# A change to a kernel

A Trainium2 kernel in raw Bass. Each change is traced through the code before it is run; then its result is given, and at the end why.

## The inputs

From the reference program:

~~~python
kernel_name = 'mk_macaron_d2_jaxref_r8_fcd4b0'
~~~

The reference program's inputs, by name, type and shape:

~~~text
L0_attn_x: float32 [16, 256, 128]
L0_attn_Wq: float32 [256, 128]
L0_attn_bq: float32 [256]
L0_attn_Wk: float32 [256, 128]
L0_attn_bk: float32 [256]
L0_attn_Wv: float32 [128, 128]
L0_attn_bv: float32 [128]
L0_attn_Wo: float32 [128, 128]
L0_attn_bo: float32 [128]
L0_attn_head_norm_w: float32 [16, 8]
L0_attn_lq1: float32 [16, 8]
L0_attn_lk1: float32 [16, 8]
L0_attn_lq2: float32 [16, 8]
L0_attn_lk2: float32 [16, 8]
L0_ffn_router_w: float32 [8, 128]
L0_ffn_experts_bias: float32 [8]
L0_ffn_w1: float32 [8, 128, 256]
L0_ffn_w3: float32 [8, 128, 256]
L0_ffn_w2: float32 [8, 256, 128]
L0_ffn_sw1: float32 [1, 128, 256]
L0_ffn_sw3: float32 [1, 128, 256]
L0_ffn_sw2: float32 [1, 256, 128]
L1_attn_q_w: float32 [128, 128]
L1_attn_k_w: float32 [128, 128]
L1_attn_v_w: float32 [128, 128]
L1_attn_o_w: float32 [128, 128]
L1_attn_cs_w1: float32 [32, 128]
L1_attn_cs_b1: float32 [32]
L1_attn_cs_w2: float32 [16, 32]
L1_attn_cs_b2: float32 [16]
L1_attn_decay_params: float32 [16, 8]
L1_ffn_ln_gamma: float32 [128]
L1_ffn_ln_beta: float32 [128]
L1_ffn_fc1_q: int32 [128, 512]
L1_ffn_fc1_scales: float32 [1, 512]
L1_ffn_fc1_bias: float32 [512]
L1_ffn_fc2_q: int32 [512, 128]
L1_ffn_fc2_scales: float32 [4, 128]
L1_ffn_fc2_bias: float32 [128]
~~~

## The kernel

This version passes the check below. Parts that the changes do not touch are left out, as marked.

~~~python
from contextlib import ExitStack
import numpy as np
import concourse.bass as bass
from concourse import mybir
F32 = mybir.dt.float32
F32R = mybir.dt.float32r
F16 = mybir.dt.float16
BF16 = mybir.dt.bfloat16
I32 = mybir.dt.int32
ALU = mybir.AluOpType
ACT = mybir.ActivationFunctionType
AX = mybir.AxisListType
P = 128
TG = 4
GN = TG * P
LN_EPS = 1e-5
REGION = 4096 + 256
# ... lines 18 to 23 stand in the diff
        self.nc, self.ctx, self.prefix = nc, ctx, prefix
        self.sems = []
# ... lines 26 to 29 left out
    def sem(self, name):
        sem = self.nc.alloc_semaphore(f"{self.prefix}_{name}")
        self.sems.append(sem)
        return sem
    def sb(self, name, shape, dt):
        return self.ctx.enter_context(self.nc.sbuf_tensor(f"{self.prefix}_{name}", shape, dt))
# ... lines 36 to 44 left out
        self.engine, self.sem, self.per_round = engine, sem, per_round
# ... lines 46 to 57 left out
class ExpertWeights:
    def __init__(self, nc, ctx, w, tiles):
        self.w = w
        D, E = w["router_T"].shape
        NE, H = E + 1, w["w1"].shape[2]
        NC = H // P
        nm = Names(nc, ctx, "exp")
# ... lines 65 to 69 left out
        self.router_lo = nm.sb("router_lo", [P, E], F16)
        self.rbias = nm.sb("rbias", [P, E], F32)
        self.ident_h = nm.sb("ident_h", [P, P], F16)
        self.earlier = nm.sb("earlier", [P, P], F16)
# ... lines 74 to 90 stand in the diff
        sp.dma_start(self.rbias[:], w["router_bias"].broadcast_to([P, E])).then_inc(self.consts_in, 16)
        sp.dma_start(self.before[:], w["earlier"]).then_inc(self.consts_in, 16)
# ... lines 93 to 98 stand in the diff
    NE = E + 1
    H = ew.up_hi.shape[3]
    NC = H // P
    NT = x.shape[1] - TG
    NG = NT // TG
    TB = 2 * TG
    BATCHES = [(0, 1), (1, 2)] + [(g, g + 2) for g in range(2, NG, 2)]
# ... lines 106 to 112 stand in the diff
        return slice(BATCHES[b][0] * TG, BATCHES[b][1] * TG)
    def size_of(b):
# ... lines 115 to 119 left out
    with ExitStack() as ctx:
        nm = Names(nc, ctx, tag)
# ... lines 122 to 124 left out
        stats = nm.sb("stats", [P, NT, 6], F32)
        mv = nm.sb("mv", [P, NT, 2], F32)
        var = nm.sb("var", [P, NT], F32)
# ... lines 128 to 134 stand in the diff
        equal = nm.sb("equal", [P, TB, E], F32)
        count = nm.sb("count", [P, TB, E], F32)
        going = nm.sb("going", [P, TB, E], F32)
        top = nm.sb("top", [P, 2, TB], F32)
        chosen = nm.sb("chosen", [P, 2, NT, E], F32)
# ... lines 140 to 153 stand in the diff
        upto = nm.sb("upto", [P, E], F32)
        all_one = nm.sb("all_one", [P, E], F32)
# ... lines 156 to 161 left out
        end_up = nm.sb("end_up", [P, 1], I32)
        pad_rows = nm.sb("pad_rows", [P, 2], I32)
        passed = nm.sb("passed", [P, SLOTS, E], F32)
        moved = nm.sb("moved", [P, SLOTS, E], F32)
# ... lines 166 to 179 stand in the diff
        o_ps = nm.ps("o_ps", [P, 2, 512], F32)
        r_ps = o_ps[:, 1, 0:NT * E].rearrange("p (t e) -> p t e", e=E)
        c_ps = o_ps[:, 1, NT * E:NT * E + 2 * (TB + 1) * E].rearrange("p (b t e) -> p b t e", b=2, e=E)
# ... lines 183 to 195 left out
        xn_hi = nm.sem("xn_hi")
        xn_lo = nm.sem("xn_lo")
# ... lines 198 to 203 left out
        scattered = nm.sem("scattered")
        gap_ready = nm.sem("gap_ready")
# ... lines 206 to 212 stand in the diff
        gT_in_psum = nm.sem("gT_in_psum")
        gT_ready = nm.sem("gT_ready")
# ... lines 215 to 218 left out
        hi_ready = nm.sem("hi_ready")
        lo_ready = nm.sem("lo_ready")
# ... lines 221 to 227 stand in the diff
        s_u = nm.sem("s_u")
        s_act = nm.sem("s_act")
# ... lines 230 to 236 left out
        def _(sp):
# ... lines 238 to 242 left out
                sp.dma_start(down[:, 0:E], w["w2"].rearrange("e (c p) d -> p e c d", p=P)).then_inc(down_in, 16)
                sp.dma_start(down[:, E], w["sw2"][0].rearrange("(c p) d -> p c d", p=P)).then_inc(down_in, 16)
# ... lines 245 to 270 stand in the diff
                pool.wait_ge(var_ready, g + 1)
                nc.gpsimd.tensor_tensor(rstd[:, g * TG:(g + 1) * TG], var[:, g * TG:(g + 1) * TG], neghalf[:, 0:TG],
                                        ALU.pow).then_inc(rstd_ready, 1)
            def scatter(g):
                batch = next(b for b in range(NB) if BATCHES[b][0] <= g < BATCHES[b][1])
                pool.wait_ge(rows_ready, batch + 1)
                pool.wait_ge(xn_lo, g + 1)
                for t in range(g * TG, (g + 1) * TG):
# ... lines 279 to 301 stand in the diff
                rstd_of(g)
            for g in range(NG):
                if g == NG - 1:
                    pads()
                scatter(g)
# ... lines 307 to 321 stand in the diff
                a.wait_ge(up_in[e], 32)
                nc.scalar.activation(ew.up_hi[:, e], up[:, e], ACT.Copy).then_inc(up_hi_done, 1)
            def normalise(g):
                a.wait_ge(shift_ready, g + 1)
                if g >= 2:
                    a.wait_ge(xn_lo, g - 1)
                for t in range(TG):
                    n = g * TG + t
                    last = nc.scalar.activation(xn[:, g % 2, t], x[:, n], ACT.Identity, bias=shift[:, n:n + 1], scale=rstd[:, n:n + 1])
# ... lines 331 to 337 stand in the diff
            def gate_tanh():
                a.wait_ge(gap_ready, NB)
# ... lines 340 to 347 left out
            def shared_high(g):
                for c in range(NC):
                    n = g * NC + c
                    a.wait_ge(s_h, n + 1)
                    if n >= HR:
                        a.wait_ge(s_done, (n - HR) // NC + 1)
                    nc.scalar.activation(h_hi[:, n % HR], h[:, c], ACT.Copy).then_inc(s_hi, 1)
# ... lines 355 to 377 left out
            for s in range(SLOTS + 3):
# ... lines 379 to 383 left out
                if s >= 3:
# ... lines 385 to 391 stand in the diff
                    if s >= HR:
                        a.wait_ge(y_in_psum, s - HR + 1)
                    nc.scalar.activation(h_hi[:, s % HR], h[:, s % 2], ACT.Copy).then_inc(hi_ready, 1)
            gate_tanh()
        @block.vector
        def _(dve):
            step = Steps(dve, dve_own, 0)
# ... lines 399 to 410 left out
            def shift_of(g):
                dve.wait_ge(rstd_ready, g + 1)
                tiles = slice(g * TG, (g + 1) * TG)
                nc.vector.scalar_tensor_tensor(shift[:, tiles], mv[:, tiles, 0], -1.0, rstd[:, tiles], ALU.mult,
                                               ALU.mult).then_inc(shift_ready, 1)
# ... lines 416 to 422 stand in the diff
                step(nc.vector.tensor_reduce(top[:, k, 0:n], values[:, 0:n], op=ALU.max, axis=AX.X))
                step(nc.vector.tensor_tensor(equal[:, 0:n], values[:, 0:n], top[:, k, 0:n].unsqueeze(2).broadcast_to([P, n, E]), ALU.is_equal))
                step(nc.vector.tensor_tensor_scan(count[:, 0:n].rearrange(flat), going[:, 0:n].rearrange(flat), equal[:, 0:n].rearrange(flat),
                                                  0.0, ALU.mult, ALU.add))
                step(nc.vector.scalar_tensor_tensor(chosen[:, k, tiles], count[:, 0:n], 1.0, equal[:, 0:n], ALU.is_equal, ALU.mult))
            def route(b):
                n, tiles = size_of(b), tiles_of(b)
                dve.wait_ge(logits_in_psum, BATCHES[b][1])
                step(nc.vector.tensor_tensor(logits[:, 0:n], r_ps[:, tiles], ew.rbias[:].unsqueeze(1).broadcast_to([P, n, E]), ALU.add))
                first_of_equals(0, logits, b)
                step(nc.vector.scalar_tensor_tensor(rest[:, 0:n], chosen[:, 0, tiles], LAST, logits[:, 0:n], ALU.mult, ALU.add))
# ... lines 434 to 439 stand in the diff
                step(nc.vector.tensor_tensor(base[:, 0:n], c_ps[:, b % 2, 0:n], run[:].unsqueeze(1).broadcast_to([P, n, E]), ALU.add))
                nc.vector.tensor_tensor(placed[:, :, 0:n], chosen[:, :, tiles], base[:, 0:n].unsqueeze(1).broadcast_to([P, 2, n, E]), ALU.mult)
                step(nc.vector.tensor_tensor(run[:], run[:], c_ps[:, b % 2, n], ALU.add))
                with nc.allow_low_precision(reason="whole numbers below 2**24"):
                    nc.vector.tensor_reduce(rows[:, :, tiles], placed[:, :, 0:n], op=ALU.add, axis=AX.X).then_inc(rows_ready, 1)
            def make_pads():
                step(nc.vector.tensor_tensor(ends[:], run[:], ew.pad_of[:, 0:E], ALU.mult))
                step(nc.vector.tensor_reduce(end[:], ends[:], op=ALU.add, axis=AX.X))
                place, spare = ew.pad_of[:, E:E + 1], ew.pad_of[:, E + 1:E + 2]
# ... lines 449 to 457 left out
            def make_tables():
# ... lines 459 to 466 left out
                step(nc.vector.tensor_tensor_scan(upto[:], all_one[:], slots_of[:], 0.0, ALU.mult, ALU.add))
                step(nc.vector.tensor_tensor(passed[:], slot_no, upto[:].unsqueeze(1).broadcast_to([P, SLOTS, E]), ALU.is_ge))
                with nc.allow_low_precision(reason="whole numbers below 2**24"):
                    nc.vector.tensor_reduce(expert_tab[:], passed[:], op=ALU.add, axis=AX.X)
# ... lines 471 to 484 stand in the diff
                step(nc.vector.tensor_scalar(gate[:, 1, 0:NT], tgap[:], -0.25, 0.25, ALU.mult, ALU.add))
            def split_low(e, n):
                dve.wait_ge(up_hi_done, n + 1)
                nc.vector.tensor_tensor(ew.up_lo[:, e], up[:, e], ew.up_hi[:, e], ALU.subtract).then_inc(up_split, 1)
            def split_down(part):
                dve.wait_ge(down_in, 32)
                step(nc.vector.tensor_copy(ew.down_hi[:, part], down[:, part]))
                nc.vector.tensor_tensor(ew.down_lo[:, part], down[:, part], ew.down_hi[:, part], ALU.subtract).then_inc(down_split, 1)
# ... lines 493 to 500 left out
            def shared_low(g):
                for c in range(NC):
                    n = g * NC + c
                    dve.wait_ge(s_hi, n + 1)
                    if n >= HR:
                        dve.wait_ge(s_done, (n - HR) // NC + 1)
                    nc.vector.tensor_tensor(h_lo[:, n % HR], h[:, c], h_hi[:, n % HR], ALU.subtract).then_inc(s_lo, 1)
            def shared_add(g):
                dve.wait_ge(s_done, g + 1)
                xs = x[:, g * TG:(g + 1) * TG].rearrange("p t d -> p (t d)")
                nc.vector.scalar_tensor_tensor(xs, o_ps[:, 0], 0.5, xs, ALU.mult, ALU.add).then_inc(s_added, 1)
            def keep_gT(s):
                dve.wait_ge(gT_in_psum, s + 1)
# ... lines 514 to 519 stand in the diff
            nc.vector.memset(either[:], 0.0)
            if first_layer:
                nc.vector.memset(ew.ones[:], 1.0)
            statistics(0)
            statistics(1)
# ... lines 525 to 532 stand in the diff
                nc.vector.tensor_tensor(ew.router_lo[:], ew.router[:], ew.router_hi[:], ALU.subtract).then_inc(router_split, 1)
# ... lines 534 to 539 left out
            for g in range(NG + 3):
# ... lines 541 to 561 left out
                if first_layer and g == 1:
# ... lines 563 to 589 stand in the diff
                nc.vector.engine_nop().then_inc(fetch_used, 1)
        @block.tensor
        def _(pe):
            def transpose_x(g):
                pe.wait_ge(xn_lo, g + 1)
                if g >= 2:
                    pe.wait_ge(xT_ready, g - 1)
# ... lines 597 to 603 stand in the diff
                if g >= 1:
# ... lines 605 to 648 left out
            def transpose_rows(s):
                pe.wait_ge(row_in[s % XR], 16 * (s // XR + 1))
                if s >= 2:
                    pe.wait_ge(gT_ready, s - 1)
                for part in range(2):
                    for j in range(J):
                        c0 = part * SLOT + j * P
# ... lines 656 to 674 left out
            def expert_down(s):
                e = experts.pop(s)
                pe.wait_ge(lo_ready, s + 1)
                if s >= 2:
                    pe.wait_ge(y_ready, s - 1)
# ... lines 680 to 688 left out
                last.then_inc(y_in_psum, 1)
            pe.wait_ge(router_split, 1) if first_layer else None
# ... lines 691 to 722 left out
            pe.wait_ge(y_ready, SLOTS)
class LaterWeights:
    def __init__(self, nc, ctx, w):
# ... lines 726 to 728 left out
        nm = Names(nc, ctx, "later")
# ... lines 730 to 741 left out
        D, QKV = w["wqkv"].shape
# ... lines 743 to 755 left out
    def load(self, sp):
        w = self.w
        sp.dma_start(self.wqkv[:], w["wqkv"]).then_inc(self.diff_in, 16)
        sp.dma_start(self.qkv_bias[:], w["qkv_bias"].broadcast_to(self.qkv_bias.shape)).then_inc(self.diff_in, 16)
        sp.dma_start(self.diff_wo[:], w["wo_T"]).then_inc(self.diff_in, 16)
        sp.dma_start(self.wo_bias[:], w["wo_bias"].broadcast_to([P, P])).then_inc(self.diff_in, 16)
# ... lines 762 to 765 left out
        sp.dma_start(self.lam_in[:], w["lam"].unsqueeze(0).broadcast_to(self.lam_in.shape)).then_inc(self.diff_in, 16)
        sp.dma_start(self.q1[:], w["fc1_q"]).then_inc(self.ffn_in, 16)
        sp.dma_start(self.s1[:], w["fc1_scales"].broadcast_to(self.s1.shape)).then_inc(self.ffn_in, 16)
        sp.dma_start(self.q2[:], w["fc2_q"].rearrange("(c p) d -> p c d", p=P)).then_inc(self.ffn_in, 16)
        sp.dma_start(self.s2[:], w["fc2_scales"].unsqueeze(0).broadcast_to(self.s2.shape)).then_inc(self.ffn_in, 16)
        sp.dma_start(self.cols[:], w["ffn1_cols"]).then_inc(self.ffn_in, 16)
        sp.dma_start(self.bias2[:], w["fc2_bias"].broadcast_to([P, P])).then_inc(self.ffn_in, 16)
# ... lines 773 to 776 left out
        sp.dma_start(self.lin_rows[:], w["rows"]).then_inc(self.lin_in, 16)
# ... lines 778 to 783 left out
    nm = Names(nc, ctx, "deq")
# ... lines 785 to 820 left out
def quantized_ffn(nc, tag, x, ident, neghalf, made, w, out_tiles=None, stored=None):
    NC = w["hi1"].shape[1] // P
    NG = x.shape[1] // TG - 1
    with ExitStack() as ctx:
        nm = Names(nc, ctx, tag)
# ... lines 826 to 840 left out
        t_ps = nm.ps("t_ps", [P, GN], F32)
# ... lines 842 to 854 left out
        y_in_psum = nm.sem("y_in_psum")
        y_ready = nm.sem("y_ready")
# ... lines 857 to 862 left out
        def _(sp):
            if out_tiles is None:
                return
            for g in range(NG):
                sp.wait_ge(z_added, g + 1)
                tiles = slice(g * TG, (g + 1) * TG)
                sp.dma_start(out_tiles[:, tiles], x[:, tiles]).then_inc(stored, 16)
            sp.wait_ge(stored, 16 * NG)
        @block.gpsimd
        def _(pool):
# ... lines 873 to 878 left out
            def add_bias(g):
                pool.wait_ge(x_kept, g + 1)
                xs = x[:, g * TG:(g + 1) * TG]
# ... lines 882 to 895 left out
        def _(a):
            def high(g):
                a.wait_ge(hT_in_psum, g + 1)
                if g >= 2:
                    a.wait_ge(y_in_psum, (g - 1) * NC)
                nc.scalar.activation(hT_hi[:, g % 2], t_ps[:], ACT.Copy).then_inc(hT_hi_ready, 1)
            def silu(g, c):
                a.wait_ge(y_in_psum, g * NC + c + 1)
                if c == 0 and g >= 2:
                    a.wait_ge(z_ready, g - 1)
                nc.scalar.activation(y[:, g % 2, c], y_ps[:, c], ACT.Silu, bias=w["bias1"][:, c:c + 1]).then_inc(y_ready, 1)
# ... lines 907 to 923 left out
        def _(dve):
# ... lines 925 to 957 left out
            def low(g):
                dve.wait_ge(hT_hi_ready, g + 1)
                nc.vector.tensor_tensor(hT_lo[:, g % 2], t_ps[:], hT_hi[:, g % 2].bitcast(F32), ALU.subtract).then_inc(hT_ready, 1)
            def add_z(g):
                dve.wait_ge(z_ready, g + 1)
                dve.wait_ge(x_biased, g + 1)
                xs = x[:, g * TG:(g + 1) * TG].rearrange("p t d -> p (t d)")
                nc.vector.scalar_tensor_tensor(xs, z_ps[:, g % 2], 0.25, xs, ALU.mult, ALU.add).then_inc(z_added, 1)
# ... lines 966 to 990 left out
        def _(pe):
# ... lines 992 to 998 left out
            def up(g, c):
                if c == 0:
                    pe.wait_ge(hT_ready, g + 1)
                if g >= 1:
                    pe.wait_ge(y_ready, (g - 1) * NC + c + 1)
# ... lines 1004 to 1006 left out
                last.then_inc(y_in_psum, 1)
            def down(g):
                pe.wait_ge(y_ready, (g + 1) * NC)
# ... lines 1010 to 1025 left out
def diff_attention(nc, tag, x, ident, neghalf, made, later, ew):
# ... lines 1027 to 1029 left out
    S = 2 * P
    NB = (x.shape[1] - TG) // 2
# ... lines 1032 to 1036 left out
    QKV = 3 * MAPS * HD - MAPS * HD // 2
    W2 = QKV // 2
# ... lines 1039 to 1045 stand in the diff
        rope_cos, rope_sin = later.rope_cos, later.rope_sin
        wqkv_hi = nm.sb("wqkv_hi", [P, QKV], F32R)
# ... lines 1048 to 1050 left out
        ident_h = nm.sb("ident_h", [P, P], F16)
# ... lines 1052 to 1059 left out
        xn = nm.sb("xn", [P, 2, P], F32)
# ... lines 1061 to 1082 left out
        on = nm.sb("on", [P, 2, HEADS, HD], F32)
# ... lines 1084 to 1089 left out
        if ew:
            yg = nm.sb("yg", [P, 2, 2, P], F32)
        fetched = nm.sem("fetched")
        fetch_added = nm.sem("fetch_added")
# ... lines 1094 to 1134 left out
        y_in_psum = nm.sem("y_in_psum")
# ... lines 1136 to 1142 left out
        def unit(u):
# ... lines 1144 to 1148 left out
        def _(sp):
            sp.wait_ge(packs_ready, 6)
            def turn(A, B, C, D, par):
# ... lines 1152 to 1155 left out
                for half in range(2):
                    wait_apart(sp, packT_ready, A * 4 + (4 if half else 1), made)
                    if C is not None:
                        wait_apart(sp, st_ready, C * STEPS + HALF * (half + 1), made)
# ... lines 1160 to 1165 stand in the diff
        @block.gpsimd
        def _(pool):
# ... lines 1168 to 1176 left out
            nc.gpsimd.memset(v[:], 0.0).then_inc(packs_ready, 1)
            nc.gpsimd.memset(k_one[:, 0].bitcast(F32), 0.0).then_inc(packs_ready, 1)
# ... lines 1179 to 1196 stand in the diff
                        pr = prob[:, u % RING].rearrange("p (m q) -> p m q", m=n)[:, :, 0:P]
                        nc.gpsimd.affine_select(out=pr, in_=pr, compare_op=ALU.is_ge, fill=0.0, base=0,
# ... lines 1199 to 1229 left out
        def _(a):
            a.wait_ge(lam_summed, 1)
            nc.scalar.activation(lam_exp[:], lam_sum[:], ACT.Exp).then_inc(lam_exped, 1)
            def turn(A, B, C, D, par):
                for u in range(STEPS):
                    if D is not None and u == 3:
                        a.wait_ge(pv_done, (D + 1) * PAIRS)
                        a.wait_ge(o_in_psum, D * 2 + 1)
                        nc.scalar.activation(oT[:, 0], ot_ps[:, 0], ACT.Copy).then_inc(oT_copied, 1)
                    if C is not None:
# ... lines 1240 to 1243 left out
                        if u == 1:
                            a.wait_ge(qmT_in_psum, C * 2 + 2)
                            nc.scalar.activation(qmT[:, par, :, 0:P], m16[1].rearrange("p (c q) -> p c q", q=P),
                                                 ACT.Copy).then_inc(qmT_ready, 1)
                        if u == 14:
# ... lines 1249 to 1251 left out
                            nc.scalar.activation(oT[:, 0], ot_ps[:, 0], ACT.Copy).then_inc(oT_copied, 1)
                    if D is not None:
                        if u == 13:
                            a.wait_ge(onT_in_psum, D + 1)
                            nc.scalar.activation(onT[:], m_ps[:, 0, 0:S], ACT.Copy).then_inc(onT_ready, 1)
                    if A is not None:
                        if u == 3:
                            a.wait_ge(xT_in_psum, A + 1)
                            nc.scalar.activation(xT_hi[:], m_ps[:, 0, 0:S], ACT.Copy).then_inc(xT_hi_ready, 1)
                        if u == 14:
# ... lines 1262 to 1266 left out
                            for j in range(2):
                                src = rot[:, j, 0:MAPS].unsqueeze(2).broadcast_to([P, MAPS, 2, HD])
                                dst = q_pack[:, par, j].rearrange("p m (r d) -> p m r d", d=2 * HD)[:, :, :, 0:HD]
                                nc.scalar.activation(dst, src, ACT.Copy).then_inc(pack_hi, 1)
                        if u == 15:
                            if not below(A, 1):
                                a.wait_ge(packT_in_psum, A * 4)
                            for j in range(2):
                                src = rot[:, j, MAPS:].unsqueeze(2).broadcast_to([P, MAPS, 2, HD])
                                dst = k_pack[:, j, :, 0:2 * HD].rearrange("p m (r d) -> p m r d", d=HD)
                                nc.scalar.activation(dst, src, ACT.Copy).then_inc(pack_hi, 1)
                        if u == 19:
# ... lines 1279 to 1282 left out
                            nc.scalar.activation(kT[:, 0:4], m16[0].rearrange("p (c q) -> p c q", q=S),
                                                 ACT.Copy).then_inc(packT_ready, 1)
                        if u in (20, 21):
                            j = u - 20
                            a.wait_ge(packT_in_psum, A * 4 + 2 + j)
                            nc.scalar.activation(qT[:, par, :, j * P:(j + 1) * P], m16[1 - j].rearrange("p (c q) -> p c q", q=P),
                                                 ACT.Copy).then_inc(packT_ready, 1)
                    if B is not None and u == 22:
                        a.wait_ge(qmT_in_psum, B * 2 + 1)
                        nc.scalar.activation(qmT[:, 1 - par, :, P:], m16[1].rearrange("p (c q) -> p c q", q=P),
                                             ACT.Copy).then_inc(qmT_ready, 1)
                    if A is not None and u == 23:
                        a.wait_ge(packT_in_psum, A * 4 + 4)
                        nc.scalar.activation(kT[:, 4:8], m16[0].rearrange("p (c q) -> p c q", q=S),
                                             ACT.Copy).then_inc(packT_ready, 1)
            turns(a, turn)
        @block.vector
        def _(dve):
# ... lines 1301 to 1318 left out
            nc.vector.tensor_reduce(lam_sum[:], lam_in[:, 0:2], op=ALU.add, axis=AX.X).then_inc(lam_summed, 1)
# ... lines 1320 to 1326 left out
            once(nc.vector.tensor_tensor(branch[:, :, 1], lam_exp[:, 1], lam_exp[:, 0], ALU.subtract))
            nc.vector.tensor_scalar(branch[:, :, 1], branch[:, :, 1], -LAMBDA_INIT, None, ALU.add).then_inc(prepared, 1)
            nc.vector.memset(q_pack[:].bitcast(F32), 0.0).then_inc(packs_ready, 1)
# ... lines 1330 to 1341 stand in the diff
                j, m0, n = (1, 2 * u, 2) if u < 16 else (0, 4 * (u - 16), 4)
                nc.vector.tensor_reduce(q_pack[:, par, j, m0:m0 + n, 3 * HD], s_ps[:, u % 2].rearrange("p (m k) -> p m k", m=n),
                                        op=ALU.max, axis=AX.X, negate=True).then_inc(max_ready, 1)
            def weigh(b, half):
# ... lines 1346 to 1352 left out
                nc.vector.tensor_tensor(weighted[:, :, 16 * half:16 * half + 16], om[:, :, :, 0:HD],
                                        inv[:].unsqueeze(3).broadcast_to([P, 2, 16, HD]), ALU.mult).then_inc(o_weighted, 1)
# ... lines 1355 to 1363 left out
            def turn(A, B, C, D, par):
                for u in range(STEPS):
# ... lines 1366 to 1374 left out
                    if ew and A is not None:
                        if u in (9, 14) and 1 <= A < NB - 1:
                            add_fetched(A, (u - 9) // 5)
                        if u == 20 and 1 <= A < NB - 1:
                            dve.wait_ge(fetch_added, A * 4)
                    if A is not None:
# ... lines 1381 to 1388 left out
                        if u == 3:
                            dve.wait_ge(xT_hi_ready, A + 1)
                            nc.vector.tensor_tensor(xT_lo[:], m_ps[:, 0, 0:S], xT_hi[:].bitcast(F32),
                                                    ALU.subtract).then_inc(xT_ready, 1)
# ... lines 1393 to 1422 left out
                    if D is not None:
# ... lines 1424 to 1432 left out
                        if u == 15:
                            dve.wait_ge(y_in_psum, D + 1)
                            xs = x[:, bass.ds(D * 2, 2)]
# ... lines 1436 to 1445 left out
            dve.wait_ge(x_added, 2 * NB)
# ... lines 1447 to 1612 left out
def linear_attention(nc, tag, x, ident, neghalf, made, later):
# ... lines 1614 to 1616 left out
    S = 2 * P
# ... lines 1618 to 1622 left out
    with ExitStack() as ctx:
        nm = Names(nc, ctx, tag)
        w_in, c_in, wo, cs2, b1, rows = later.lin_w, later.lin_c, later.lin_wo, later.lin_cs2, later.lin_b1, later.lin_rows
# ... lines 1626 to 1638 left out
        xn = nm.sb("xn", [P, TG, P], F32)
# ... lines 1640 to 1678 left out
        y_ready = nm.sem("y_ready")
# ... lines 1680 to 1682 left out
        def pairs(engine, group):
# ... lines 1684 to 1775 left out
        def _(dve):
# ... lines 1777 to 1792 left out
            def low(g, b):
                dve.wait_ge(xT_hi_ready, g + 1)
                nc.vector.tensor_tensor(xT_lo[:, b], tkq_ps[:], xT_hi[:, b].bitcast(F32), ALU.subtract).then_inc(xT_ready, 1)
# ... lines 1796 to 1811 left out
            nc.vector.tensor_scalar(half_b2[:], rows[:, 0:1], 0.5, None, ALU.mult).then_inc(prepared, 1)
# ... lines 1813 to 1820 left out
            def scan(g, b, f):
# ... lines 1822 to 1829 left out
                if not early(g, 1) or f >= STATES:
                    dve.wait_ge(y_ready, n + 1 - STATES)
                nc.vector.tensor_tensor_scan(state[:, f % STATES], lam_ps[:, b], kv[:, f % RING],
                                             0.0, ALU.mult, ALU.add).then_inc(state_ready, 1)
            def add_out(g, b):
                dve.wait_ge(y_used, (g + 1) * NF)
                xs = x[:, bass.ds(g * TG, TG)].rearrange("p t d -> p (t d)")
                nc.vector.tensor_tensor(xs, xs, o_ps[:, b], ALU.add).then_inc(x_added, 1)
# ... lines 1838 to 1859 left out
        def _(pe):
# ... lines 1861 to 1887 left out
            def output(g, b, f):
                pe.wait_ge(y_ready, g * NF + f + 1)
# ... lines 1890 to 1920 left out
def build(nc, phases, x_d, const, ins, out_d):
    T = x_d.shape[0] * x_d.shape[1] // P
    with ExitStack() as ctx:
        nm = Names(nc, ctx, "all")
# ... lines 1925 to 1934 left out
        with nc.Block() as block:
            @block.sync
            def _(sp):
                sp.dma_start(ident[:], const["ident"]).then_inc(experts.consts_in, 16)
                for q in range(4):
                    tiles = slice(q * T // 4, (q + 1) * T // 4)
                    sp.dma_start(x[:, tiles], x_tiles[:, tiles]).then_inc(x_in[q], 16)
                    if q == 0:
                        experts.load_consts(sp)
                if "a" not in phases:
                    sp.wait_ge(experts.consts_in, experts.CONSTS)
# ... lines 1946 to 1949 left out
            def _(dve):
                nc.vector.memset(neghalf[:], -0.5)
                nc.vector.memset(x[:, T:], 0.0).then_inc(made, 1)
# ... lines 1953 to 1967 left out
        else:
            with nc.Block() as block:
                @block.sync
                def _(sp):
                    sp.dma_start(out_tiles, x[:, 0:T]).then_inc(stored, 16)
                    sp.wait_ge(stored, 16)
_NAMES = ['L0_attn_x', 'L0_attn_Wq', 'L0_attn_bq', 'L0_attn_Wk', 'L0_attn_bk', 'L0_attn_Wv', 'L0_attn_bv', 'L0_attn_Wo', 'L0_attn_bo', 'L0_attn_head_norm_w', 'L0_attn_lq1', 'L0_attn_lk1', 'L0_attn_lq2', 'L0_attn_lk2', 'L0_ffn_router_w', 'L0_ffn_experts_bias', 'L0_ffn_w1', 'L0_ffn_w3', 'L0_ffn_w2', 'L0_ffn_sw1', 'L0_ffn_sw3', 'L0_ffn_sw2', 'L1_attn_q_w', 'L1_attn_k_w', 'L1_attn_v_w', 'L1_attn_o_w', 'L1_attn_cs_w1', 'L1_attn_cs_b1', 'L1_attn_cs_w2', 'L1_attn_cs_b2', 'L1_attn_decay_params', 'L1_ffn_ln_gamma', 'L1_ffn_ln_beta', 'L1_ffn_fc1_q', 'L1_ffn_fc1_scales', 'L1_ffn_fc1_bias', 'L1_ffn_fc2_q', 'L1_ffn_fc2_scales', 'L1_ffn_fc2_bias']
def layout(inputs):
# ... lines 1976 to 1979 left out
    d["router_T"] = a["L0_ffn_router_w"].T
    d["router_bias"] = a["L0_ffn_experts_bias"].reshape(1, -1)
    d["earlier"] = np.triu(np.ones((P, P), np.float32), 1)
    E = d["router_T"].shape[1]
# ... lines 1984 to 1991 stand in the diff
    d["wo_bias"] = a["L0_attn_bo"].reshape(1, -1)
    d["head_w"] = a["L0_attn_head_norm_w"].reshape(-1, 1)
    d["lam"] = np.stack([a["L0_attn_lq1"], a["L0_attn_lq2"], a["L0_attn_lk1"], a["L0_attn_lk2"]])
# ... lines 1995 to 2030 left out
~~~

## The check

Each version is built for the chip and then run in the instruction-level simulator with its race detector on. The run must end, and the outputs must be finite and agree with the reference within bounds. A version can fail by a data race, a semaphore race, a deadlock, NaN or inf, wrong values, a read of memory that it has not written, or a refusal by the build. The simulator fills memory that was never written with NaN and refuses most reads of bytes that still belong to an earlier tile.

## Change 1, to the kernel above

~~~diff
--- before.py
+++ after.py
@@ -18,6 +18,7 @@
 PAD = 16
 SLOT = 256
 SLOTS = 39
+ROW = 2 * P + 4
 LAMBDA_INIT = 0.8 - 0.6
 class Names:
     def __init__(self, nc, ctx, prefix):
@@ -74,17 +75,19 @@
         self.ones = nm.sb("ones", [P, P], F16)
         self.region = nm.sb("region", [P, E], F32)
         self.slot_row = nm.sb("slot_row", [P, SLOTS], F32)
-        self.pad_of = nm.sb("pad_of", [P, E + 2], F32)
-        self.zeros = nm.sb("zeros", [P, PAD * 2 * P], F16)
-        self.y_rows = nm.sb("y_rows", [P, 2, tiles], I32)
+        self.pad_of = nm.sb("pad_of", [P, E + 3], F32)
+        self.zeros = nm.sb("zeros", [P, PAD * ROW], F16)
+        self.pair_row = nm.sb("pair_row", [P, tiles], F32)
         self.gate = nm.sb("gate", [P, 2, tiles], F32)
         self.router = nm.sb("router", [P, E], F32)
         self.before = nm.sb("before", [P, P], F32)
         self.consts_in = nm.sem("consts_in")
         rows = E * REGION + P * PAD + P
-        self.xs = nc.dram_tensor("exp_xs", [rows, 2 * P], F16, kind="Internal").ap()
-        self.ys = nc.dram_tensor("exp_ys", [SLOTS * SLOT, P], F32, kind="Internal").ap()
-    CONSTS = 7 * 16
+        pairs = 2 * P * tiles
+        self.xs = nc.dram_tensor("exp_xs", [rows, ROW], F16, kind="Internal").ap()
+        self.ys = nc.dram_tensor("exp_ys", [pairs + P, P], F32, kind="Internal").ap()
+        self.results = self.ys[0:pairs].rearrange("(n p i) d -> p n i d", p=P, i=2)
+    CONSTS = 8 * 16
     def load_consts(self, sp):
         w, E = self.w, self.region.shape[1]
         sp.dma_start(self.router[:], w["router_T"]).then_inc(self.consts_in, 16)
@@ -93,6 +96,7 @@
         sp.dma_start(self.region[:], w["region"].broadcast_to([P, E])).then_inc(self.consts_in, 16)
         sp.dma_start(self.slot_row[:], w["slot_row"].broadcast_to([P, SLOTS])).then_inc(self.consts_in, 16)
         sp.dma_start(self.pad_of[:], w["pad_of"]).then_inc(self.consts_in, 16)
+        sp.dma_start(self.pair_row[:], w["pair_row"]).then_inc(self.consts_in, 16)
 def sorted_moe(nc, tag, x, ident, neghalf, made, ew, first_layer, fetched_here, x_in=None, later=None):
     w = ew.w
     E = ew.router_hi.shape[1]
@@ -106,7 +110,7 @@
     NB = len(BATCHES)
     J = SLOT // P
     XR, HR, YR = 8, 4, 4
-    HELD = 6
+    YG = 2 if first_layer else 4
     AHEAD = 4
     LAST = -3.0e38
     def tiles_of(b):
@@ -128,7 +132,8 @@
         rstd = nm.sb("rstd", [P, NT], F32)
         shift = nm.sb("shift", [P, NT], F32)
         xn = nm.sb("xn", [P, 2, TG, P], F32)
-        xh = nm.sb("xh", [P, NT, 2, P], F16)
+        xh = nm.sb("xh", [P, NT, ROW], F16)
+        xh_words = xh[:, :, 2 * P:].bitcast(F32)
         xT = nm.sb("xT", [P, NG, 2, GN], F16)
         logits = nm.sb("logits", [P, TB, E], F32)
         rest = nm.sb("rest", [P, TB, E], F32)
@@ -140,14 +145,11 @@
         either = nm.sb("either", [P, NB, TB + 1, E], F16)
         base = nm.sb("base", [P, TB, E], F32)
         placed = nm.sb("placed", [P, 2, TB, E], F32)
-        later_by = nm.sb("later_by", [P, E], F32)
-        shifted = nm.sb("shifted", [P, 2, NT, E], F32)
-        shift_by = nm.sb("shift_by", [P, 2, NT], F32)
         run = nm.sb("run", [P, E], F32)
         rows = nm.sb("rows", [P, 2, NT], I32)
         gap = nm.sb("gap", [P, NT], F32)
         tgap = nm.sb("tgap", [P, NT], F32)
-        y_rows, gate = ew.y_rows, ew.gate
+        gate = ew.gate
         n_of = nm.sb("n_of", [P, E], F32)
         filled = nm.sb("filled", [P, E, NT * P // SLOT], F32)
         slots_of = nm.sb("slots_of", [P, E], F32)
@@ -166,14 +168,16 @@
         slot_at = nm.sb("slot_at", [P, SLOTS], F32)
         row_tab = nm.sb("row_tab", [P, SLOTS], I32)
         expert_tab = nm.sb("expert_tab", [P, SLOTS], I32)
-        xg = nm.sb("xg", [P, XR, J, 2 * P], F16)
+        own_region = nm.sb("own_region", [P, SLOTS], F32)
+        dest = nm.sb("dest", [P, SLOTS, J], I32)
+        xg = nm.sb("xg", [P, XR, J, ROW], F16)
         xgT = nm.sb("xgT", [P, 2, 2, SLOT], F16)
         act = nm.sb("act", [P, 2, 512], F32)
         h = nm.sb("h", [P, 2, 512], F32)
         h_hi = nm.sb("h_hi", [P, HR, 512], F16)
         h_lo = nm.sb("h_lo", [P, HR, 512], F16)
         y_sb = nm.sb("y_sb", [P, YR, J, P], F32)
-        yg = nm.sb("yg", [P, 2, TG, 2, P], F32)
+        yg = nm.sb("yg", [P, YG, TG, 2, P], F32)
         t_ps = nm.ps("t_ps", [P, 2, 2 * GN], F16)
         g_ps = nm.ps("g_ps", [P, 2, 512], F32)
         u_ps = nm.ps("u_ps", [P, 2, 512], F32)
@@ -206,7 +210,7 @@
         tgap_ready = nm.sem("tgap_ready")
         tables_ready = nm.sem("tables_ready")
         pads_ready = nm.sem("pads_ready")
-        y_rows_ready = nm.sem("y_rows_ready")
+        dest_ready = nm.sem("dest_ready")
         zeroed = nm.sem("zeroed")
         spare_in = nm.sem("spare_in")
         row_in = [nm.sem(f"row_in{i}") for i in range(XR)]
@@ -221,7 +225,7 @@
         y_in_psum = nm.sem("y_in_psum")
         y_ready = nm.sem("y_ready")
         y_stored = [nm.sem(f"y_stored{i}") for i in range(YR)]
-        fetched = [nm.sem(f"fetched{i}") for i in range(2)]
+        fetched = [nm.sem(f"fetched{i}") for i in range(YG)]
         x_added = nm.sem("x_added")
         fetch_used = nm.sem("fetch_used")
         s_g = nm.sem("s_g")
@@ -245,26 +249,27 @@
             if later:
                 later.load(sp)
             if first_layer:
-                sp.wait_ge(zeroed, 1)
+                sp.wait_ge(zeroed, 2)
                 spare = ew.xs[E * REGION:E * REGION + P * PAD]
                 sp.dma_start(spare.rearrange("(p r) d -> p (r d)", p=P), ew.zeros[:]).then_inc(spare_in, 16)
             def fetch_rows(s):
                 row = sp.value_load(row_tab[0:1, s:s + 1], min_val=0, max_val=E * REGION + P * PAD - SLOT)
                 if s >= XR:
                     sp.wait_ge(gT_in_psum, s - XR + 1)
+                    sp.wait_ge(dest_ready, s - XR + 1)
                 sp.dma_start(xg[:, s % XR], ew.xs[bass.ds(row, SLOT)].rearrange("(j p) d -> p j d", p=P)).then_inc(row_in[s % XR], 16)
-            def store_rows(s):
-                sp.wait_ge(y_ready, s + 1)
-                sp.dma_start(ew.ys[s * SLOT:(s + 1) * SLOT].rearrange("(j p) d -> p j d", p=P), y_sb[:, s % YR]).then_inc(y_stored[s % YR], 16)
             sp.wait_ge(scattered, (2 * NT + 2) * 16)
             if first_layer:
                 sp.wait_ge(spare_in, 16)
             sp.wait_ge(tables_ready, 1)
-            for s in range(SLOTS + HELD):
-                if s < SLOTS:
-                    fetch_rows(s)
-                if s >= HELD:
-                    store_rows(s - HELD)
+            for s in range(SLOTS):
+                fetch_rows(s)
+            for i in range(YR):
+                sp.wait_ge(y_stored[i], 16 * J * len(range(i, SLOTS, YR)))
+            for k in range(fetched_here):
+                if k >= YG:
+                    sp.wait_ge(fetch_used, k - YG + 1)
+                sp.dma_start(yg[:, k % YG], ew.results[:, k * TG:(k + 1) * TG]).then_inc(fetched[k % YG], 16)
         @block.gpsimd
         def _(pool):
             def rstd_of(g):
@@ -279,23 +284,21 @@
                     for k in range(2):
                         nc.gpsimd.indirect_dma_start(
                             out=ew.xs, out_offset=bass.IndirectOffsetOnAxis(ap=rows[:, k, t:t + 1], axis=0),
-                            in_=xh[:, t].rearrange("p a d -> p (a d)"), in_offset=None).then_inc(scattered, 16)
+                            in_=xh[:, t], in_offset=None).then_inc(scattered, 16)
             def pads():
                 pool.wait_ge(pads_ready, 1)
                 for k, unit in enumerate((PAD, 1)):
                     nc.gpsimd.indirect_dma_start(
                         out=ew.xs.rearrange("(n r) d -> n (r d)", r=unit),
                         out_offset=bass.IndirectOffsetOnAxis(ap=pad_rows[:, k:k + 1], axis=0),
-                        in_=ew.zeros[:, 0:unit * 2 * P], in_offset=None).then_inc(scattered, 16)
-            def fetch(k):
-                if k >= 2:
-                    pool.wait_ge(fetch_used, k - 1)
-                for t in range(TG):
-                    for i in range(2):
-                        nc.gpsimd.indirect_dma_start(
-                            out=yg[:, k % 2, t, i], out_offset=None, in_=ew.ys,
-                            in_offset=bass.IndirectOffsetOnAxis(ap=y_rows[:, i, k * TG + t:k * TG + t + 1], axis=0),
-                        ).then_inc(fetched[k % 2], 16)
+                        in_=ew.zeros[:, 0:unit * ROW], in_offset=None).then_inc(scattered, 16)
+            def send(s):
+                pool.wait_ge(dest_ready, s + 1)
+                pool.wait_ge(y_ready, s + 1)
+                for j in range(J):
+                    nc.gpsimd.indirect_dma_start(
+                        out=ew.ys, out_offset=bass.IndirectOffsetOnAxis(ap=dest[:, s, j:j + 1], axis=0),
+                        in_=y_sb[:, s % YR, j], in_offset=None).then_inc(y_stored[s % YR], 16)
             if first_layer:
                 nc.gpsimd.memset(ew.zeros[:].bitcast(F32), 0.0).then_inc(zeroed, 1)
             for g in range(AHEAD):
@@ -307,15 +310,7 @@
                 for n in ahead_at(g):
                     rstd_of(n)
             for s in range(SLOTS):
-                pool.wait_ge(hi_ready, s + 1)
-                if s >= HR:
-                    pool.wait_ge(y_in_psum, s - HR + 1)
-                nc.gpsimd.tensor_tensor(h_lo[:, s % HR], h[:, s % 2], h_hi[:, s % HR], ALU.subtract).then_inc(lo_ready, 1)
-            for i in range(YR):
-                pool.wait_ge(y_stored[i], 16 * len(range(i, SLOTS, YR)))
-            pool.wait_ge(y_rows_ready, 1)
-            for k in range(fetched_here):
-                fetch(k)
+                send(s)
         @block.scalar
         def _(a):
             def split_high(e):
@@ -331,7 +326,7 @@
                 last.then_inc(xn_ready, 1)
             def high(g):
                 a.wait_ge(xn_ready, g + 1)
-                nc.scalar.activation(xh[:, g * TG:(g + 1) * TG, 0], xn[:, g % 2], ACT.Copy).then_inc(xn_hi, 1)
+                nc.scalar.activation(xh[:, g * TG:(g + 1) * TG, 0:P], xn[:, g % 2], ACT.Copy).then_inc(xn_hi, 1)
             def keep_xT(g):
                 a.wait_ge(xT_in_psum, g + 1)
                 nc.scalar.activation(xT[:, g].rearrange("p a n -> p (a n)"), t_ps[:, g % 2], ACT.Copy).then_inc(xT_ready, 1)
@@ -385,7 +380,7 @@
                     n = s - 3
                     a.wait_ge(y_in_psum, n + 1)
                     if n >= YR:
-                        a.wait_ge(y_stored[n % YR], 16 * (n // YR))
+                        a.wait_ge(y_stored[n % YR], 16 * J * (n // YR))
                     nc.scalar.activation(y_sb[:, n % YR].rearrange("p j d -> p (j d)"), o_ps[:, n % 2, 0:J * P], ACT.Copy).then_inc(y_ready, 1)
                 if s < SLOTS:
                     a.wait_ge(h_ready, s + 1)
@@ -416,7 +411,7 @@
             def low(g):
                 dve.wait_ge(xn_hi, g + 1)
                 tiles = slice(g * TG, (g + 1) * TG)
-                nc.vector.tensor_tensor(xh[:, tiles, 1], xn[:, g % 2], xh[:, tiles, 0], ALU.subtract).then_inc(xn_lo, 1)
+                nc.vector.tensor_tensor(xh[:, tiles, P:2 * P], xn[:, g % 2], xh[:, tiles, 0:P], ALU.subtract).then_inc(xn_lo, 1)
             def first_of_equals(k, values, b):
                 n, tiles = size_of(b), tiles_of(b)
                 flat = "p t e -> p (t e)"
@@ -434,6 +429,8 @@
                 first_of_equals(1, rest, b)
                 nc.vector.tensor_tensor(either[:, b, 0:n], chosen[:, 0, tiles], chosen[:, 1, tiles], ALU.add).then_inc(either_ready, 1)
                 nc.vector.tensor_tensor(gap[:, tiles], top[:, 0, 0:n], top[:, 1, 0:n], ALU.subtract).then_inc(gap_ready, 1)
+                step(nc.vector.tensor_tensor(rest[:, 0:n], chosen[:, 0, tiles], ew.region[:].unsqueeze(1).broadcast_to([P, n, E]), ALU.mult))
+                nc.vector.tensor_reduce(xh_words[:, tiles, 0], rest[:, 0:n], op=ALU.add, axis=AX.X)
             def place_rows(b):
                 n, tiles = size_of(b), tiles_of(b)
                 dve.wait_ge(ranks_in_psum, b + 1)
@@ -471,14 +468,8 @@
                 step(nc.vector.tensor_tensor(moved[:], passed[:], jump[:].unsqueeze(1).broadcast_to([P, SLOTS, E]), ALU.mult))
                 step(nc.vector.tensor_reduce(slot_at[:], moved[:], op=ALU.add, axis=AX.X))
                 step(nc.vector.tensor_tensor(slot_at[:], slot_at[:], ew.slot_row[:], ALU.add))
+                step(nc.vector.tensor_scalar(own_region[:], expert_tab[:], float(REGION), None, ALU.mult))
                 nc.vector.tensor_copy(row_tab[:], slot_at[:]).then_inc(tables_ready, 1)
-            def make_y_rows():
-                step(nc.vector.tensor_tensor(later_by[:], upto[:], slots_of[:], ALU.subtract))
-                step(nc.vector.tensor_tensor(later_by[:], later_by[:], ew.region[:], ALU.subtract))
-                step(nc.vector.tensor_tensor(shifted[:].rearrange("p k t e -> p (k t) e"), chosen[:].rearrange("p k t e -> p (k t) e"),
-                                             later_by[:].unsqueeze(1).broadcast_to([P, 2 * NT, E]), ALU.mult))
-                step(nc.vector.tensor_reduce(shift_by[:], shifted[:], op=ALU.add, axis=AX.X))
-                nc.vector.tensor_tensor(y_rows[:, :, 0:NT], rows[:], shift_by[:], ALU.add).then_inc(y_rows_ready, 1)
             def gates():
                 dve.wait_ge(tgap_ready, 1)
                 nc.vector.tensor_scalar(gate[:, 0, 0:NT], tgap[:], 0.25, 0.25, ALU.mult, ALU.add)
@@ -514,6 +505,15 @@
                 if s >= 2:
                     dve.wait_ge(u_ready, s - 1)
                 nc.vector.tensor_copy(xgT[:, s % 2].rearrange("p a n -> p (a n)"), t_ps[:, s % 2, 0:2 * SLOT]).then_inc(gT_ready, 1)
+            def address(s):
+                words = xg[:, s % XR, :, 2 * P:].bitcast(F32)
+                nc.vector.scalar_tensor_tensor(dest[:, s], words[:, :, 0], own_region[:, s:s + 1], words[:, :, 1],
+                                               ALU.not_equal, ALU.add).then_inc(dest_ready, 1)
+            def slot_low(s):
+                dve.wait_ge(hi_ready, s + 1)
+                if s >= HR:
+                    dve.wait_ge(y_in_psum, s - HR + 1)
+                nc.vector.tensor_tensor(h_lo[:, s % HR], h[:, s % 2], h_hi[:, s % HR], ALU.subtract).then_inc(lo_ready, 1)
             nc.vector.memset(going[:, :, 1:], 1.0)
             nc.vector.memset(going[:, :, 0], 0.0)
             nc.vector.memset(all_one[:], 1.0)
@@ -525,8 +525,13 @@
             if first_layer:
                 dve.wait_ge(ew.consts_in, ew.CONSTS)
             nc.vector.tensor_copy(run[:], ew.region[:])
+            nc.vector.tensor_copy(xh_words[:, :, 1], ew.pair_row[:])
             shift_of(0)
             if first_layer:
+                dve.wait_ge(zeroed, 1)
+                pad_words = ew.zeros[:].bitcast(F32).rearrange("p (r w) -> p r w", w=ROW // 2)
+                nc.vector.memset(pad_words[:, :, P:P + 1], -1.0)
+                nc.vector.tensor_copy(pad_words[:, :, P + 1], ew.pad_of[:, E + 2:E + 3].broadcast_to([P, PAD])).then_inc(zeroed, 1)
                 nc.vector.tensor_copy(ew.earlier[:], ew.before[:])
                 nc.vector.tensor_copy(ew.ident_h[:], ident[:])
                 step(nc.vector.tensor_copy(ew.router_hi[:], ew.router[:]))
@@ -563,27 +568,29 @@
                     split_down(slice(E, NE))
                 if first_layer and g == NG:
                     split_down(slice(0, E))
-            make_y_rows()
             keep_gT(0)
+            address(0)
             for s in range(SLOTS):
                 if s + 1 < SLOTS:
                     keep_gT(s + 1)
+                    address(s + 1)
+                if s >= 1:
+                    slot_low(s - 1)
                 dve.wait_ge(act_ready, s + 1)
                 dve.wait_ge(u_ready, s + 1)
-                if s >= 2:
-                    dve.wait_ge(lo_ready, s - 1)
                 nc.vector.tensor_tensor(h[:, s % 2], act[:, s % 2], u_ps[:, s % 2], ALU.mult).then_inc(h_ready, 1)
+            slot_low(SLOTS - 1)
             gates()
             n_added = 0
             dve.wait_ge(s_added, NG)
             for k in range(fetched_here):
-                dve.wait_ge(fetched[k % 2], 16 * 2 * TG * (k // 2 + 1))
+                dve.wait_ge(fetched[k % YG], 16 * (k // YG + 1))
                 for i in range(2):
                     if i:
                         dve.wait_ge(x_added, n_added)
                     for t in range(TG):
                         n = k * TG + t
-                        last = nc.vector.scalar_tensor_tensor(x[:, n], yg[:, k % 2, t, i], gate[:, i, n:n + 1], x[:, n], ALU.mult, ALU.add)
+                        last = nc.vector.scalar_tensor_tensor(x[:, n], yg[:, k % YG, t, i], gate[:, i, n:n + 1], x[:, n], ALU.mult, ALU.add)
                         last.then_inc(x_added, 1)
                         n_added += 1
                 dve.wait_ge(x_added, n_added)
@@ -597,7 +604,7 @@
                 for part in range(2):
                     for t in range(TG):
                         c0 = part * GN + t * P
-                        last = nc.tensor.transpose(t_ps[:, g % 2, c0:c0 + P], xh[:, g * TG + t, part], ew.ident_h[:])
+                        last = nc.tensor.transpose(t_ps[:, g % 2, c0:c0 + P], xh[:, g * TG + t, part * P:(part + 1) * P], ew.ident_h[:])
                 last.then_inc(xT_in_psum, 1)
             def router_product(g):
                 pe.wait_ge(xT_ready, g + 1)
@@ -1039,7 +1046,6 @@
     SCALE = HD ** -0.5
     PACK = 32
     RMS_EPS = 1e-6
-    FETCH_AT = (17, 19, 21, 23)
     with ExitStack() as ctx:
         nm = Names(nc, ctx, tag)
         qkv_bias, wo_bias, head_w, lam_in = later.qkv_bias, later.wo_bias, later.head_w, later.lam_in
@@ -1160,6 +1166,10 @@
                     for r in range(4):
                         rows, ch = slice(32 * r, 32 * r + 32), slice(4 * half, 4 * half + 4)
                         sp.dma_start(k_one[rows, par, r, ch], kT[rows, ch]).then_inc(k_one_ready[half], 16)
+                if ew and A + 2 < NB:
+                    if A >= 1:
+                        sp.wait_ge(fetch_added, A * 4)
+                    sp.dma_start(yg[:], ew.results[:, 2 * A + 4:2 * A + 6]).then_inc(fetched, 16)
             turns(sp, turn)
             for half in range(2):
                 sp.wait_ge(k_one_ready[half], NB * 64)
@@ -1179,18 +1189,8 @@
             pool.wait_ge(packs_ready, 4)
             nc.gpsimd.memset(v[:, :, :, :, HD:HD + 1].rearrange("p a b c d -> p (a b c) d"), 1.0).then_inc(packs_ready, 1)
             nc.gpsimd.memset(k_pack[:, :, :, 3 * HD:3 * HD + 1].rearrange("p a b c -> p (a b) c"), 1.0).then_inc(packs_ready, 1)
-            def fetch(A, n):
-                if n == 0 and A >= 1:
-                    pool.wait_ge(fetch_added, A * 4)
-                i, t = divmod(n, 2)
-                tile = 2 * A + 4 + t
-                nc.gpsimd.indirect_dma_start(
-                    out=yg[:, i, t], out_offset=None, in_=ew.ys,
-                    in_offset=bass.IndirectOffsetOnAxis(ap=ew.y_rows[:, i, tile:tile + 1], axis=0)).then_inc(fetched, 16)
             def turn(A, B, C, D, par):
                 for u in range(STEPS):
-                    if ew and A is not None and A + 2 < NB and u in FETCH_AT:
-                        fetch(A, FETCH_AT.index(u))
                     if C is not None:
                         key, m0, n = unit(u)
                         wait_apart(pool, exp_ready, C * STEPS + u + 1, made)
@@ -1330,12 +1330,12 @@
             nc.vector.memset(k_pack[:].bitcast(F32), 0.0).then_inc(packs_ready, 1)
             def add_fetched(A, i):
                 if i == 0:
-                    dve.wait_ge(fetched, A * 64)
+                    dve.wait_ge(fetched, A * 16)
                 else:
                     dve.wait_ge(fetch_added, A * 4 - 2)
                 for t in range(2):
                     n = A * 2 + 2 + t
-                    nc.vector.scalar_tensor_tensor(x[:, n], yg[:, i, t], ew.gate[:, i, n:n + 1], x[:, n],
+                    nc.vector.scalar_tensor_tensor(x[:, n], yg[:, t, i], ew.gate[:, i, n:n + 1], x[:, n],
                                                    ALU.mult, ALU.add).then_inc(fetch_added, 1)
             def maxima(B, u, par):
                 dve.wait_ge(s_ready, B * STEPS + u + 1)
@@ -1984,8 +1984,10 @@
     d["region"] = (np.arange(E, dtype=np.float32) * REGION).reshape(1, -1)
     d["slot_row"] = (np.arange(SLOTS, dtype=np.float32) * SLOT).reshape(1, -1)
     p = np.arange(P)
+    T = d["x"].shape[0] * d["x"].shape[1]
     d["pad_of"] = np.concatenate([p[:, None] // PAD == np.arange(E), p[:, None] % PAD,
-                                  E * REGION + P * PAD + p[:, None]], axis=1).astype(np.float32)
+                                  E * REGION + P * PAD + p[:, None], 2 * T + 2 * (p[:, None] % 64)], axis=1).astype(np.float32)
+    d["pair_row"] = (2 * np.arange(T, dtype=np.float32)).reshape(-1, P).T
     d["wqkv"] = np.concatenate([a["L0_attn_Wq"], a["L0_attn_Wk"], a["L0_attn_Wv"]], axis=0).T
     d["qkv_bias"] = np.concatenate([a["L0_attn_bq"], a["L0_attn_bk"], a["L0_attn_bv"]]).reshape(1, -1)
     d["wo_T"] = a["L0_attn_Wo"].T
~~~

### Trace

1. Hunks in order.
- `ROW = 2*P + 4`: 260 fp16 per row, 520 bytes.
- ExpertWeights: `pad_of` gains a column, `zeros` widens, `y_rows` becomes `pair_row`, `xs` rows widen, `ys` has `pairs + P` rows, `results` is a view, `CONSTS` is 8*16.
- `load_consts`: one more DMA, `pair_row`.
- sorted_moe buffers: `YG`, `xh` as `[P, NT, ROW]`, `xh_words`, `own_region`, `dest`, `xg`, `yg`; shift buffers removed.
- Semaphores: `dest_ready` replaces `y_rows_ready`; `fetched` has YG entries.
- SP: `zeroed` 2, extra wait in `fetch_rows`, stores removed, plain reads of `results`.
- Pool: `send(s)` scatters y; `fetch` and the `h_lo` subtraction removed.
- ACT: `xh` slice, `y_stored` times J.
- DVE: region word, `own_region`, `address`, `slot_low`, pad words, new `fetched` counts.
- PE: `xh` slice.
- diff_attention: fetch moves from Pool to SP, `yg` index order swaps.
- layout: `pad_of` column and `pair_row`.

2. Constants. The increments on `consts_in` are ident, router, rbias, before, region, slot_row, pad_of, pair_row: eight, matching `8 * 16`. `pad_of` concatenates E+1+1+1 columns, matching `E + 3`. `pair_row` on the host is `(2*arange(T)).reshape(-1,P).T`, so element [p,n] is 2(128n+p). The `tiles` argument is passed on unseen lines; `[:, :, 1]` of `xh_words` needs it equal to NT, which the `results` size also presumes.

3. Address arithmetic. `results` is `"(n p i) d -> p n i d"`, so token (n,p), choice i is row 256n+2p+i. Word 0 is the region of the first choice, because `rest` becomes `chosen[:, 0]` times region, then is summed. Then `dest = (word0 != own_region) + word1`: a slot of the first-choice expert gives i=0, the second gives i=1. `gate[:, i]` pairs with that. `own_region` is `expert_tab * REGION`; `expert_tab` is followed by stepped instructions before it is read. All values are whole numbers far below 2**24. So every pair row has one writer, and no row of `results` stays unwritten.

4. Padding rows. Word 0 is -1.0, so they get 1 + 2T + 2(p%64). `SLOTS = 39` fits T=4096: the maximum is 8192+126+1 = 8319, and `ys` has 8320 rows. In bounds. Expert pads cover 256 rows after the end, and the spare region is stored from the same `zeros`, so all rows that a slot reads hold valid words. Unused slots carry -1.0 too.
Are the words harmful when moved as fp16? 8192+2q has low half q*0x800, at most 0xF800; an fp16 NaN or inf needs bit 0x400 as well. -1.0 is 0xBF80/0x0000. Token values below 8192 give low halves in multiples of 0x1000. None is NaN.

5. Who writes the words before the scatter? Word 1 is copied at the start of DVE. Word 0 is an unstepped `tensor_reduce` in `route(b)`. `scatter` waits `rows_ready, batch + 1`, incremented by a later DVE instruction in `place_rows(b)`, after several `step` waits. `placed` is likewise an unstepped producer with a stepped instruction before its reader, so the wait of that `step` covers it. The new product overwrites `rest` only after its stepped readers, and the unstepped `tensor_reduce` that reads it is covered by the later `step` waits in `place_rows(b)`. Alignment: column 256 is byte 512 and rows are 520 bytes, so fp32 operands start on 4 bytes.

6. `zeros`. Pool memset makes `zeroed` 1; DVE waits 1, writes words 128 and 129 of each 130-word row, and makes it 2; SP waits 2. Pool's `pads` waits `pads_ready`, incremented later by DVE. Pool's memset precedes its first wait on DVE, so no cycle.

7. Slot loop on DVE. s=0: keep_gT(0), address(0), keep_gT(1), address(1), h(0). s=1: keep_gT(2), address(2), slot_low(0) waits `hi_ready` 1, h(1). s=2: slot_low(1) waits `hi_ready` 2, then h(2) overwrites h[0]; ACT has read it, since hi(0) precedes hi(1), and slot_low(0) ran two turns ago. The removed `lo_ready` wait is covered by the wait for `hi_ready` 2: ACT's hi(1) waited for h(1), which follows slot_low(0) on DVE.
Middle, s=20: slot_low(19) waits `hi_ready` 20 and `y_in_psum` 16, so h_lo[3] from slot 15 has been consumed. Last: slot_low(38) runs after the loop.
Could PE's down(n) wait for low(n) while DVE waits in keep_gT(n+2)? That needs transpose_rows(n+2) placed behind down(n). The PE loop is left out. ACT holds y three slots back and DVE already takes keep_gT(s+1) before h(s), which points to transposes well ahead; no printed line closes a cycle.

8. `xg` reuse. SP waits both `gT_in_psum` and `dest_ready` at s-7; for s=8 that is slot 0 transposed and addressed. `address(s)` follows `keep_gT(s)`, whose `gT_in_psum` wait implies PE's `row_in` wait. Closed.

9. `send(s)`. It waits `dest_ready` and `y_ready`, then two DMAs of 16. ACT for n=4 waits 16*2*1 on y_stored[0]; for n=38 it waits 32*9 on y_stored[2]. Only complete sums are waited for. SP's final counts are 10,10,10,9 sends times 32. Reads of `results` start after all four. `fetched` waits 16 per round and reuse follows `fetch_used`.

10. Repeated trash rows. One DMA may name a padding destination many times, and j=0 and j=1 of one slot can too: a single pad row and a 16-row pad group can carry the same p. The DMA page of the Trainium skill says that of repeated scatter indices one writer's data lands; nothing reads those rows. Still, two unordered writes to one DRAM row are a race if the detector resolves scatter indices. Between slots, experts e and e+4 share indices; sends four apart are ordered by `y_stored` through ACT, and four nonempty experts give that distance. Only the pair within a slot stays open. Whether the detector follows scatter addresses is not shown.

11. Attention. SP in turn A≥1 waits `fetch_added` 4A, made by DVE's add_fetched(A) at u=9 and 14; before that `packT_ready` of the same turn was waited, so nothing circular. DVE in turn A waits 16A, the count of fetches in turns 0..A-1, one in flight at a time. Tiles 2A+4 and 2A+5 meet n in turn A+1. `yg[:, t, i]` matches the view. A is used unguarded by the neighbouring SP lines, so a None was turned away on unseen lines.

12. Space. Later layers add 8 KiB for `yg` and lose about 2 KiB of shift buffers; the total cannot be formed.

13. Weighing. Values, counts and bounds agree. The riskiest new access is the scatter into `ys`, closed for the real rows by `sp.wait_ge(y_stored[i], 16 * J * len(range(i, SLOTS, YR)))`. The leftover doubt is the write-write overlap on trash rows, then the unseen PE order. The forecast is a pass.

Verdict before the run: it passes the check (chance of passing: 69 in 100).

### Result

The version failed with a data race.

~~~text
RaceCondition: Single-core race (core 0)
WRITE(exp_ys) without proper synchronization with prior op WRITE(exp_ys) that updates moe0_y_stored2 to 272, but this WRITE only waited on moe0_y_stored2 >= 256. Both are SDMA packets (numbered per (queue, engine) ring, over the whole run, in the order their producers registered them): prior is packet #134 on SWDGE queue 0 (qPoolDynamic) engine 15; current is packets on SWDGE queue 0 (qPoolDynamic) engines 0,1,2,3 (#135 on engine 0): one is a single packet on engine 15 and the other is sprayed over several engines, of which that one is not known to move, alone, the bytes both touch, so no ring [cut]
Prior Instruction I-1255 :  PL DMACopy out=[dt.float32@exp_ys_set:[[128, 8320], [1, 128]]] in=[dt.float32@moe0_y_sb_set+512:[[1024, 128], [1, 128]], dt.int32@moe0_dest_set+68:[[78, 128], [1, 1]], R[Pool_last_index_1253]] queue=qPoolDynamic mode=Copy oob_is_err=True cce_op=AluOpType.bypass single_packet=False ant_dge_precooked=False  update:S[moe0_y_stored2]+=16
Current Instruction I-1258 :  PL DMACopy out=[dt.float32@exp_ys_set:[[128, 8320], [1, 128]]] in=[dt.float32@moe0_y_sb_set+640:[[1024, 128], [1, 128]], dt.int32@moe0_dest_set+69:[[78, 128], [1, 1]], R[Pool_last_index_1256]] queue=qPoolDynamic mode=Copy oob_is_err=True cce_op=AluOpType.bypass single_packet=False ant_dge_precooked=False  update:S[moe0_y_stored2]+=16
~~~

## Trying a fix

Step 10 found it. dest+68 and dest+69 are j=0 and j=1 of slot 34, on moe0_y_stored2: the second write needs 272, and eight earlier sends gave only 256. A wait in send between the halves orders them whatever padding addresses coincide.

~~~diff
--- before.py
+++ after.py
@@ -297,4 +297,6 @@
                 pool.wait_ge(y_ready, s + 1)
                 for j in range(J):
+                    if j:
+                        pool.wait_ge(y_stored[s % YR], 16 * (J * (s // YR) + j))
                     nc.gpsimd.indirect_dma_start(
                         out=ew.ys, out_offset=bass.IndirectOffsetOnAxis(ap=dest[:, s, j:j + 1], axis=0),
~~~

For slot 34 the new wait asks for 16 * (2 * 8 + 1) = 272 before j=1 is issued. Earlier sends on that semaphore are complete through ACT's wait, so the count means exactly j=0. The wait depends only on a DMA already issued, so it closes no cycle, and totals are unchanged. Left are padding rows shared by a slot's j=1 and j=0 of the next slot, likely absent, and faults in the attention or the later layer. Chance of passing: 83 in 100.

The patched version passed the check.

The run confirms the order between a slot's halves; the patched version was not run on a chip. The patch cures the fault for the check, but with more order than needed: in all 39 slots j=1 waits for j=0, shared row or not, so that overlap is given up. The new wait also puts a slot's j=0 before every later send. A slot's j=1 still has no order against j=0 of the next slot, and the forecast's "likely absent" for a shared row there guesses at left-out lines.

## Why change 1 failed

The rule that decides is the check's: two writes to the same DRAM rows that nothing orders are a race. The DMA page of the Trainium skill agrees that placing two DMAs on one queue does not order their writes.

Before the change, SP stored each slot to rows of its own, `ew.ys[s * SLOT:(s + 1) * SLOT]`, so padding results met nobody else's.

A chip's output would not be harmed: `results` is `self.ys[0:pairs]`, so no line reads the discard rows.

On a chip. Only the checker objects to this; by the code and the pages no harm to the result on a chip follows (not run).

The trace in hindsight. Step 10 reached the exact pair, "the pair within a slot stays open", and step 13 then forecast a pass. It let "nothing reads those rows" and doubt about the detector weigh against a rule already printed: a version fails by a data race, and the check makes no exception for memory that nothing reads.

The printed code sufficed for the hazard: `2 * T + 2 * (p[:, None] % 64)` allows 64 discard rows, while a slot can hold up to 256 padding rows; `send` looped over `j` with no wait, which is where the patched version adds one. What was left to work out was whether, with these inputs, any slot's two halves meet. Whole 16-row groups are aligned and do not cross row 128, so the overlap is likely a single pad row meeting a group, the case that step 10 names; the lines that place pads are left out.

Step 4 closed the padding addresses on bounds and NaN alone and did not ask who else writes them. Step 7 says that `slot_low(0)` ran two turns before h(2); by its own listing it ran one turn before, at s=1, which does not change its conclusion.

To carry over. When a scatter sends padding to shared discard rows, check that two DMAs in flight together cannot name the same row; the race check objects even if no line ever reads it.
